# A change to a kernel

A Trainium2 kernel in raw Bass. Each change is traced through the code before it is run; then its result is given, and at the end why.

## The inputs

From the reference program:

~~~python
kernel_name = 'mk_hybrid_d2_jaxref_r8_38f5f3'
~~~

The reference program's inputs, by name, type and shape:

~~~text
L0_attn_a_x: float32 [4, 512, 128]
L0_attn_a_Q: float32 [64, 128, 16]
L0_attn_a_K: float32 [64, 128, 16]
L0_attn_a_V: float32 [64, 128, 16]
L0_attn_a_W: float32 [128, 64, 16]
L0_attn_b_gain: float32 []
L0_attn_b_w_q: float32 [128, 128]
L0_attn_b_w_k: float32 [128, 128]
L0_attn_b_w_v: float32 [128, 128]
L0_attn_b_w_o: float32 [128, 128]
L0_ffn_Wqkv: float32 [6, 128, 3072]
L0_ffn_q_scale: float32 [6, 64]
L0_ffn_k_scale: float32 [6, 64]
L0_ffn_Wo: float32 [6, 1024, 128]
L0_ffn_ln_g: float32 [6, 128]
L0_ffn_ln_b: float32 [6, 128]
L0_ffn_W1: float32 [6, 128, 682]
L0_ffn_b1: float32 [6, 682]
L0_ffn_W2: float32 [6, 341, 128]
L0_ffn_b2: float32 [6, 128]
L1_attn_a_w_qkv: float32 [128, 384]
L1_attn_a_w_out: float32 [128, 128]
L1_attn_a_b_out: float32 [128]
L1_attn_b_W: float32 [128, 128]
L1_attn_b_proj: float32 [128]
L1_attn_b_concat_w: float32 [128, 256]
L1_attn_b_concat_b: float32 [128]
L1_ffn_w_gate: float32 [16, 128]
L1_ffn_w1_e: float32 [16, 64, 128]
L1_ffn_w3_e: float32 [16, 64, 128]
L1_ffn_w2_e: float32 [16, 128, 64]
L1_ffn_w1_s: float32 [128, 128]
L1_ffn_w3_s: float32 [128, 128]
L1_ffn_w2_s: float32 [128, 128]
~~~

## The kernel

This version passes the check below. Parts that the changes do not touch are left out, as marked.

~~~python
from contextlib import ExitStack
import numpy as np
import concourse.bass as bass
from concourse import mybir
F32 = mybir.dt.float32
BF16 = mybir.dt.bfloat16
ALU = mybir.AluOpType
ACT = mybir.ActivationFunctionType
AX = mybir.AxisListType
P = 128
D = 128
B, S = 4, 512
TPB = S // P
NT = B * TPB
NEG = -1.0e30
LN_EPS = 1e-5
def wait(eng, sem, value):
    if isinstance(value, int) and value <= 0:
        return
    eng.wait_ge(sem, value)
def slot(t):
    return (t // TPB) * (TPB + 1) + t % TPB + 1
class Pool_:
    def __init__(self, nc, ctx, tag):
        self.nc, self.ctx, self.tag = nc, ctx, tag
    def sb(self, name, shape, dt=F32):
        return self.ctx.enter_context(self.nc.sbuf_tensor(f"{self.tag}_{name}", shape, dt))
    def ps(self, name, shape, dt=F32):
        return self.ctx.enter_context(self.nc.psum_tensor(f"{self.tag}_{name}", shape, dt))
    def sem(self, name):
        return self.ctx.enter_context(self.nc.semaphore(f"{self.tag}_{name}"))
def layernorm(nc, tag, src, dst):
    with ExitStack() as ctx:
        new = Pool_(nc, ctx, tag)
        stats = new.sb("stats", [P, NT, 6])
        mean_var = new.sb("mean_var", [P, NT, 2])
        log_var = new.sb("log_var", [P, NT])
        rstd = new.sb("rstd", [P, NT])
        stats_ready, moments_ready, eps_added, rstd_ready, centred, dve_chain = (
            new.sem(n) for n in ("stats", "moments", "eps_added", "rstd_ready", "centred", "chain"))
        block = ctx.enter_context(nc.Block())
        @block.vector
        def _(dve):
            for t in range(NT):
                dve.bn_stats(stats[:, t, :], src[:, slot(t), :]).then_inc(stats_ready, 1)
            for t in range(NT):
                dve.wait_ge(stats_ready, t + 1)
                dve.bn_aggr(mean_var[:, t, :], stats[:, t, :]).then_inc(moments_ready, 1)
            dve.wait_ge(moments_ready, NT)
            dve.tensor_scalar(log_var[:, :], mean_var[:, :, 1], LN_EPS, None, ALU.add).then_inc(eps_added, 1)
            dve.wait_ge(rstd_ready, 2)
            for t in range(NT):
                dve.tensor_scalar(dst[:, slot(t), :], src[:, slot(t), :], mean_var[:, t, 0:1],
                                  rstd[:, t:t + 1], ALU.subtract, ALU.mult).then_inc(centred, 1)
        @block.scalar
        def _(act):
            act.wait_ge(eps_added, 1)
# ... lines 58 to 63 stand in the diff
KEYS = WINDOW + P
WINDOWS = P // WINDOW
SEEN = 2 * WINDOW
PAIRS = HEADS // 2
FF_CHUNKS = [(0, 128), (128, 128), (256, FF - 256)]
def rotary_base():
# ... lines 70 to 74 left out
    base = ((half + np.float32(0.4 * DH)) / np.float32(1.4 * DH)).astype(np.float32)
    scale = (base[None, :] ** ((t - S // 2) / (WINDOW // 2))[:, None]).astype(np.float32)
    scale = np.concatenate([scale, scale], -1)
    cos, sin = np.cos(freqs), np.sin(freqs)
# ... lines 79 to 103 stand in the diff
    with ExitStack() as ctx:
        new = Pool_(nc, ctx, tag)
        w_qk = new.sb("w_qk", [P, 2, 2 * INNER])
        w_v = new.sb("w_v", [P, 2, INNER])
        w_o = new.sb("w_o", [P, PAIRS, D])
# ... lines 109 to 115 left out
        centre = new.sb("centre", [P, P])
# ... lines 117 to 121 left out
        R = new.sb("R", [P, B, S + 1])
# ... lines 123 to 140 left out
        rstd = new.sb("rstd", [P, S])
# ... lines 142 to 145 left out
        ps_s = new.ps("ps_s", [P, 1024])
        ps_m = [new.ps(f"ps_m{n}", [P, 512]) for n in range(2)]
# ... lines 148 to 156 stand in the diff
         o_ready, y_full, x1_ready) = (new.sem(n) for n in (
             "s_full", "max_ready", "diff_ready", "exp_ready", "sum_ready", "inv_ready", "p_ready", "pT_full",
             "pT_ready", "pv_done", "o_ready", "y_full", "x1_ready"))
        (cen_full, msq_ready, var_full, mlog_ready, rstd_ready, xg_ready, xn_ready, g_full, gelu_ready, u_full,
# ... lines 161 to 166 stand in the diff
                self.s, self.k, n = s, k, TPB * s + k
                self.i, self.a, self.o, self.w, self.p = n, n - 1, n - 2, n - 3, k % 2
                self.front, self.attend, self.out, self.add = (0 <= n - lag < STEPS for lag in range(4))
                self.m = s - 1 if k == 3 else s - 2
                self.mlp = 0 <= self.m < SUPER
                self.ws = s if k == 3 else s - 1
# ... lines 173 to 211 left out
                def copy(q, row, w, at, n):
                    for u in range(2):
                        sp.dma_start(values[SEEN * u + at:SEEN * u + at + n, p, w, :],
                                     v_rows[row:row + n, q, u, :]).then_inc(done, 16)
# ... lines 216 to 249 left out
        def _(pool):
# ... lines 251 to 315 left out
            def step(t):
# ... lines 317 to 326 left out
                if t.front:
# ... lines 328 to 330 left out
                    norm_qk(i, 1)
            pool.wait_ge(base_loaded, 48)
# ... lines 333 to 343 stand in the diff
                tab = table[:, s // B, k, 2 * g:2 * g + 2, :]
                cos = tab[:, 0, :].unsqueeze(1).to_broadcast([P, HEADS, DH])
                wait(dve, squared, 4 * i + 2 * g + 2)
                wait(dve, summed, 2 * i + g)
                dve.tensor_tensor(cos_part[:, :].rearrange("p (h e) -> p h e", e=DH),
                                  ps_f[:, :].rearrange("p (h e) -> p h e", e=DH), cos, ALU.mult)
# ... lines 350 to 369 left out
            def shifted_logits(a, pa):
                bank = ps_s[:, :].rearrange("p (c k) -> p c k", k=SEEN)
# ... lines 372 to 391 left out
            def step(t):
# ... lines 393 to 424 left out
                for e in exits(s, k):
                    at = slot(TPB * (e % B))
                    wait(dve, exit_full, e - SUPER + 5)
                    for n in range(2):
                        dims = slice(DH * n, DH * n + DH)
                        last = dve.tensor_tensor(
# ... lines 431 to 436 stand in the diff
        @block.scalar
        def _(act):
            def square(i, c):
                wait(act, proj_full, 4 * i + c + 1)
                wait(act, sumsq_ready, 2 * i + c // 2)
                act.activation(squares[:, c % 2, :], ps_f[:, 512 * (c % 2):512 * (c % 2) + 512],
                               ACT.Square).then_inc(squared, 1)
# ... lines 444 to 457 left out
            def step(t):
# ... lines 459 to 501 left out
                if t.front:
# ... lines 503 to 507 left out
                    act.activation(v_rows[:, p, :, :].rearrange("p u x -> p (u x)"), ps_f[:, :],
                                   ACT.Copy).then_inc(v_ready, 1)
                if t.attend:
                    wait(act, diff_ready, a + 1)
                    act.activation(probs[:, 1 - p, :, :], probs[:, 1 - p, :, :], ACT.Exp).then_inc(exp_ready, 1)
                if t.mlp and k == 0:
# ... lines 514 to 519 stand in the diff
        @block.tensor
        def _(pe):
            def project(s, k, c):
                i = TPB * s + k
                pe.matmul(ps_f[:, 512 * (c % 2):512 * (c % 2) + 512], R[:, s % B, P * k:P * k + P],
                          w_qk[:, s % 2, 512 * c:512 * c + 512], start=True, stop=True).then_inc(proj_full, 1)
# ... lines 526 to 533 left out
            def scores(a, j):
                pa, bank = j % 2, ps_s[:, :].rearrange("p (h x) -> p h x", h=2)
# ... lines 536 to 540 left out
                for c in range(PAIRS):
                    for w in range(WINDOWS):
                        q = slice(WINDOW * w, WINDOW * w + WINDOW)
                        for h in range(2):
                            rows = slice(DH * h, DH * h + DH)
                            at = P * pa + WINDOW * (w - 1)
# ... lines 547 to 576 left out
            def step(t):
# ... lines 578 to 662 left out
                for e in exits(s, k):
                    wait(pe, x_ready, B + e + 1)
                    wait(pe, v_ready, STEPS)
                    wait(pe, added, e - SUPER + 4)
                    for n in range(2):
                        for j in range(TPB):
# ... lines 669 to 679 stand in the diff
    with ExitStack() as ctx:
        new = Pool_(nc, ctx, tag)
        banks = [new.ps(f"bank{b}", [P, TPB, P]) for b in range(B)]
        turned, copied = new.sem("turned"), new.sem("copied")
        block = ctx.enter_context(nc.Block())
        @block.tensor
        def _(pe):
            for b in range(B):
                for j in range(TPB):
                    last = pe.transpose(banks[b][:, j, :], Y[:, slot(TPB * b + j), :], ident[:, :])
                last.then_inc(turned, 1)
        @block.vector
        def _(dve):
# ... lines 693 to 764 stand in the diff
        neg_max = new.sb("neg_max", [P, 2, 2])
        row_sum = new.sb("row_sum", [P, 2, 2])
# ... lines 767 to 769 left out
        oT = new.sb("oT", [P, S])
        ps_x = new.ps("ps_x", [P, 512])
# ... lines 772 to 781 stand in the diff
        block = ctx.enter_context(nc.Block())
        class Now:
            def __init__(self, i):
                self.i, self.a, self.o = i, i - 1, i - 2
                self.front = i < STEPS
                self.out = 2 <= i
            def has(self, slot):
# ... lines 789 to 795 left out
        def _(sp):
            def load(i, p):
                done = (w_loaded0, w_loaded1)[p]
                sp.dma_start(w_pair[:, p, :, :], dram["a_qkv"][i % PAIRS]).then_inc(done, 16)
            def load_out(i, p):
                done = (out_loaded0, out_loaded1)[p]
# ... lines 802 to 831 stand in the diff
                    wait(dve, s_full, 2 * u + h + 1)
                    wait(dve, exp_ready, 2 * (u - 2) + h + 1)
                    dve.tensor_reduce(neg_max[:, t % 2, h:h + 1], ps_s[t % 2][h][:, 0:cols(t)], AX.X, ALU.max,
                                      negate=True).then_inc(max_ready, 1)
            def normalize(a, t):
# ... lines 837 to 841 left out
                for h in range(2):
                    dve.tensor_scalar(probs[:, t % TPB, h, 0:cols(t)], probs[:, t % TPB, h, 0:cols(t)],
# ... lines 844 to 851 stand in the diff
                    if s.has(t - 1):
                        normalize(a, t - 1)
                    if s.front and t == 1:
                        wait(dve, k_full, i + 1)
                        wait(dve, s_full, 2 * TPB * (i - 1))
                        dve.tensor_copy(kT[:, p, :], ps_x[:, :]).then_inc(k_ready, 1)
                    if s.front and t == 2:
                        wait(dve, v_full, i + 1)
                        wait(dve, pv_done, TPB * (i - 1))
                        dve.tensor_copy(v[:, p, :, :], ps_x[:, :].rearrange("p (j e) -> p j e", e=P)).then_inc(v_ready, 1)
                    if s.out and t == 3:
                        wait(dve, z_full, o + 1)
                        tiles = X[:, 5 * (o // PAIRS) + 1:5 * (o // PAIRS) + 5, :]
                        wait(dve, x_added, o)
# ... lines 866 to 871 stand in the diff
            def exp(a, t):
                u = TPB * a + t
                for h in range(2):
# ... lines 875 to 877 left out
                    act.activation(probs[:, t, h, 0:cols(t)], ps_s[t % 2][h][:, 0:cols(t)], ACT.Exp,
# ... lines 879 to 887 left out
            def step(s, p):
                i, a, o = s.i, s.a, s.o
                for t in range(TPB):
# ... lines 891 to 894 left out
                    if s.front and t == 0:
                        wait(act, q_full, i + 1)
                        wait(act, s_full, 2 * TPB * (i - 1))
                        act.activation(qT[:, p, :], ps_x[:, :], ACT.Copy, scale=1.0 / P).then_inc(q_ready, 1)
                    if s.out and t == 2:
# ... lines 900 to 905 stand in the diff
            def scores(a, p, t):
                u = TPB * a + t
                if t == 0:
                    wait(pe, q_ready, a + 1)
                    wait(pe, k_ready, a + 1)
# ... lines 911 to 927 left out
            def weigh_values(a, p, t):
# ... lines 929 to 931 left out
                if k == 0:
                    wait(pe, o_ready, (a if t == 0 else a - 1))
                    wait(pe, v_ready, (a + 1 if t == 0 else a))
                for c in range(k + 1):
                    for h in range(2):
                        last = pe.matmul(ps_o[DH * h:DH * h + DH, P * k:P * k + P], v[:, p, c, DH * h:DH * h + DH],
                                         probsT[:, t % 2, h, P * c:P * c + P], start=(c == 0), stop=(c == k))
# ... lines 939 to 944 stand in the diff
                    if s.has(t - 2):
                        turn(a, t - 2)
                    if s.has(t - 3):
# ... lines 948 to 965 stand in the diff
                        wait(pe, (out_loaded0, out_loaded1)[p], 16 * (o // 2 + 1))
                        wait(pe, o_ready, o + 1)
                        wait(pe, v_ready, i + 1 if s.front else STEPS)
                        wait(pe, x_added, o)
                        for t_ in range(TPB):
# ... lines 971 to 977 stand in the diff
def block_diagonal(pool, tile_, size, done, inside, outside):
# ... lines 979 to 981 left out
    pool.affine_select(out=tile_, in_=tile_, compare_op=ALU.is_ge, fill=outside, base=0,
# ... lines 983 to 986 left out
def channel_attention(nc, tag, X, Y, ident, dram):
    GROUPS = TPB * 2 * HEADS
    MIX = 0.5 / np.sqrt(0.5)
    with ExitStack() as ctx:
        new = Pool_(nc, ctx, tag)
        YT = new.sb("YT", [P, NT, P])
# ... lines 993 to 1012 left out
        made = new.sem("made")
# ... lines 1014 to 1019 left out
        block = ctx.enter_context(nc.Block())
        SCALE = float(1.0 / np.sqrt(np.float32(S)))
        @block.gpsimd
        def _(pool):
            block_diagonal(pool, block_mask[:, :, :], HD_B, made, 0.0, NEG)
# ... lines 1025 to 1065 left out
        def _(act):
            for b in range(B):
                act.wait_ge(qkv_full, b + 1)
                for bank in range(2):
                    last = act.activation(sq[:, 512 * bank:512 * bank + 512],
                                          ps_qk[:, 2 * bank:2 * bank + 2, :, :].rearrange("p j w d -> p (j w d)"),
                                          ACT.Square)
                last.then_inc(squared, 1)
                act.wait_ge(summed, b + 1)
                act.activation(ss[:, :], ss[:, :], ACT.Sqrt).then_inc(rooted, 1)
                act.activation(vT[:, :], ps_v[:, :], ACT.Copy).then_inc(v_ready, 1)
                act.wait_ge(max_ready, b + 1)
                act.activation(probs[:, :], logits[:, :], ACT.Exp, bias=neg_max[:, 0:1],
                               accum_out=row_sum[:, 0:1]).then_inc(exp_ready, 1)
                act.wait_ge(o_full, b + 1)
                act.activation(oT[:, :], ps_o[:, :], ACT.Copy).then_inc(o_ready, 1)
# ... lines 1082 to 1106 left out
        new = Pool_(nc, ctx, tag)
# ... lines 1108 to 1112 left out
        (loaded, squared, summed, rooted, chain, scaled, turned) = (new.sem(n) for n in (
            "loaded", "squared", "summed", "rooted", "chain", "scaled", "turned"))
        block = ctx.enter_context(nc.Block())
        @block.sync
        def _(sp):
            sp.dma_start(w[:, :, :], dram["b_w"].rearrange("n o e -> o n e")).then_inc(loaded, 16)
            sp.dma_start(gain[:, :], dram["b_gain"].partition_broadcast(P)).then_inc(loaded, 16)
        @block.scalar
        def _(act):
            act.wait_ge(summed, 1)
            act.activation(norm[:, :], norm[:, :], ACT.Sqrt).then_inc(rooted, 1)
# ... lines 1124 to 1143 left out
        def _(pe):
            pe.wait_ge(scaled, 4)
            for n in range(4):
                last = pe.transpose(ps_w[:, n, :], w[:, n, :], ident[:, :])
            last.then_inc(turned, 1)
HALF_WIN, WIN = 32, 64
# ... lines 1150 to 1152 left out
def window_attention(nc, tag, X, Y, ident, identb, dram):
    SPAN = S + 2 * HALF_WIN
# ... lines 1155 to 1158 left out
    QUAD, WIDTH = 4, 2 * (DH_W + 1)
    HALF = HEADS // 2
    with ExitStack() as ctx:
        new = Pool_(nc, ctx, tag)
        padded = new.sb("padded", [P, B, SPAN])
# ... lines 1164 to 1182 left out
        oT = new.sb("oT", [P, P])
        ps_s = new.ps("ps_s", [P, QUAD, 512])
# ... lines 1185 to 1198 stand in the diff
            def __init__(self, n):
                self.a, self.o, self.w = n, n - 1, n - 2
                self.attend, self.out, self.add = n < NT, 0 <= n - 1 < NT, 0 <= n - 2 < NT
                self.b = n // TPB + 1
                self.q = n % TPB == 0 and self.b < B
                self.k = n % TPB == 1 and self.b < B
# ... lines 1205 to 1214 left out
        def _(sp):
            sp.dma_start(w_qkv[:, :, :].rearrange("p a d -> p (a d)"), dram["w_qkv"]).then_inc(w_loaded, 16)
            sp.dma_start(w_out[:, :], dram["w_out"]).then_inc(out_loaded, 16)
            sp.dma_start(bias[:, :], dram["w_bias"].partition_broadcast(P)).then_inc(out_loaded, 16)
        @block.gpsimd
        def _(pool):
# ... lines 1221 to 1266 left out
            def step(t):
# ... lines 1268 to 1288 left out
                if t.add:
                    wait(pool, out_loaded, 32)
                    pool.tensor_tensor(X[:, slot(w), :], X[:, slot(w), :], bias[:, :], ALU.add).then_inc(biased, 1)
            run(step)
        @block.vector
        def _(dve):
            for r in range(QUAD):
# ... lines 1296 to 1305 stand in the diff
            dve.memset(values[0:LOCAL, :, :, :, DH_W:DH_W + 1], 1.0).then_inc(placed, 1)
            dve.memset(values[LOCAL:KEYS_W, :, :, :, WIDTH - 1:WIDTH], 1.0).then_inc(placed, 1)
# ... lines 1308 to 1342 left out
        def _(act):
# ... lines 1344 to 1347 left out
            def copy_k(b):
                wait(act, k_full, b + 1)
                wait(act, s_full, 2 * TPB * (b - 1))
                act.activation(kT[:, b % 2, HALF_WIN:HALF_WIN + S], ps_p[:, :], ACT.Copy).then_inc(k_ready, 1)
            def copy_pT(o, h):
                wait(act, pT_full, 2 * o + h + 1)
                wait(act, pv_done, o - 1)
                act.activation(probsT[:, o % 2, HALF * h:HALF * h + HALF, :].rearrange("p h t -> p (h t)"),
                               ps_t[0:KEYS_W, :], ACT.Copy).then_inc(pT_ready, 1)
            def exp(a, h):
# ... lines 1358 to 1367 stand in the diff
            act.activation(vg[LOCAL:KEYS_W, :, :, :].rearrange("p b h e -> p (b h e)"), ps_o[LOCAL:KEYS_W, :],
                           ACT.Copy).then_inc(vg_ready, 1)
# ... lines 1370 to 1394 left out
        def _(pe):
# ... lines 1396 to 1408 left out
            def scores(a, h):
# ... lines 1410 to 1428 left out
                for m in range(QUAD):
                    for c in range(BLOCKS_W):
                        block_ = slice(HALF_WIN * c, HALF_WIN * c + HALF_WIN)
                        at = P * j + HALF_WIN * c
# ... lines 1433 to 1444 left out
            def weigh_values(o):
                for x in range(HEADS):
                    for c in range(BLOCKS_W):
                        block_ = slice(HALF_WIN * c, HALF_WIN * c + HALF_WIN)
                        last = pe.matmul(ps_o[block_, WIDTH * x:WIDTH * x + WIDTH], probsT[:, o % 2, x, block_],
# ... lines 1450 to 1461 stand in the diff
            for b in range(B):
                tokens = padded[:, b, HALF_WIN:HALF_WIN + S].rearrange("p (g x) -> p g x", x=WIN)[:, :, 0]
                last = pe.matmul(ps_o[LOCAL:KEYS_W, P * b:P * b + P], tokens, w_qkv[:, 2, :], start=True, stop=True,
                                 tile_position=(0, LOCAL))
            last.then_inc(vg_full, 1)
            pe.wait_ge(made, MADE)
            pe.wait_ge(quartered, QUAD)
# ... lines 1469 to 1511 left out
EXPERTS, EXPERT_FF, GROUPS, TOP_GROUPS, TOP_K = 16, 64, 4, 2, 4
PER_GROUP = EXPERTS // GROUPS
BLOCKS = EXPERTS + 2
WIDE = BLOCKS * EXPERT_FF
# ... lines 1516 to 1523 left out
        new = Pool_(nc, ctx, tag)
        YT = new.sb("YT", [P, NT, P])
# ... lines 1526 to 1544 left out
        normed = Normed(nc, new, X, Y, ident, [ps_t[0], ps_t[1], ps_out[1], ps_u[1]],
                        lambda b: [(YT[:, TPB * b:TPB * b + TPB, :].rearrange("p j t -> p (j t)"), slice(0, P))])
        (made, gate_full, scored, chain, combined) = (new.sem(n) for n in (
            "made", "gate_full", "scored", "chain", "combined"))
# ... lines 1549 to 1551 left out
        block = ctx.enter_context(nc.Block())
# ... lines 1553 to 1714 left out
        new = Pool_(nc, ctx, tag)
        YT = new.sb("YT", [P, NT, P])
# ... lines 1717 to 1737 left out
        block = ctx.enter_context(nc.Block())
        CHAIN = 11
        @block.sync
        def _(sp):
            sp.dma_start(w[:, :], dram["t_w"]).then_inc(loaded, 16)
            sp.dma_start(proj[:, :], dram["t_proj"].partition_broadcast(P)).then_inc(loaded, 16)
            sp.dma_start(w_cat[:, :, :], dram["t_cat"].rearrange("(a p) h -> p a h", p=P)).then_inc(loaded, 16)
            sp.dma_start(bias[:, :], dram["t_bias"].partition_broadcast(P)).then_inc(loaded, 16)
# ... lines 1746 to 1785 left out
        def _(act):
            for j in range(TPB):
                act.wait_ge(h_full, j + 1)
                act.activation(hp[:, :, :], ps_h[:, :, :], ACT.Tanh).then_inc(tanh_ready, 1)
                act.wait_ge(max_ready, j + 1)
                act.activation(prob[:, 0, 0:2], score[:, 0:2], ACT.Exp, bias=neg_max[:, 0:1],
                               accum_out=total[:, 0:1])
                act.activation(prob[:, 0, 2:3], score[:, 2:3], ACT.Copy, scale=0.0)
                act.activation(prob[:, 1, :], score[:, :], ACT.Exp, bias=neg_max[:, 1:2],
                               accum_out=total[:, 1:2]).then_inc(exp_ready, 1)
                act.wait_ge(biased, j + 1)
                act.activation(res[:, :, :], res[:, :, :], ACT.Tanh).then_inc(out_ready, 1)
# ... lines 1798 to 1816 left out
        new = Pool_(nc, ctx, "load")
        loaded, made = new.sem("loaded"), new.sem("made")
        block = ctx.enter_context(nc.Block())
        @block.sync
        def _(sp):
            for b in range(B):
                sp.dma_start(X[:, 5 * b + 1:5 * b + 5, :],
                             dram["x"][b].rearrange("(j p) d -> p j d", p=P)).then_inc(loaded, 16)
            sp.wait_ge(loaded, 16 * B)
            w_gate, w_g, w_u, w_d, weights_loaded = moe
            sp.dma_start(w_gate[:, :], dram["m_gate"]).then_inc(weights_loaded, 16)
            sp.dma_start(w_g[:, :], dram["m_g"]).then_inc(weights_loaded, 16)
            sp.dma_start(w_u[:, :], dram["m_u"]).then_inc(weights_loaded, 16)
            sp.dma_start(w_d[:, :, :], dram["m_d"].rearrange("(c p) d -> p c d", p=P)).then_inc(weights_loaded, 16)
        @block.gpsimd
        def _(pool):
            pool.memset(ident[:, :], 0.0).then_inc(made, 1)
            pool.wait_ge(made, 1)
            pool.affine_select(out=ident[:, :], in_=ident[:, :], compare_op=ALU.not_equal, fill=1.0, base=0,
                               pattern=[[-1, P]], channel_multiplier=1).then_inc(made, 1)
            pool.wait_ge(made, 2)
            pool.tensor_copy(identb[:, :], ident[:, :])
        @block.vector
        def _(dve):
            for b in range(B):
                dve.memset(X[:, 5 * b, :], 0.0)
# ... lines 1843 to 1845 left out
        block = ctx.enter_context(nc.Block())
        @block.sync
        def _(sp):
            for b in range(B):
                sp.dma_start(out[b].rearrange("(j p) d -> p j d", p=P),
                             X[:, 5 * b + 1:5 * b + 5, :]).then_inc(stored, 16)
            sp.wait_ge(stored, 16 * B)
# ... lines 1853 to 1881 left out
def build(nc, dram, out):
    with ExitStack() as ctx:
        new = Pool_(nc, ctx, "all")
        X = new.sb("X", [P, B * (TPB + 1), D])
        Y = new.sb("Y", [P, B * (TPB + 1), D])
        ident = new.sb("ident", [P, P])
        identb = new.sb("identb", [P, P], BF16)
        table = new.sb("table", [P, DEPTH, TPB, 4, DH])
        moe = (new.sb("m_gate", [P, EXPERTS]), new.sb("m_g", [P, WIDE]), new.sb("m_u", [P, WIDE]),
               new.sb("m_d", [P, CHUNKS * TURNS, D]), new.sem("m_loaded"))
        load_stream(nc, dram, X, ident, identb, moe)
        with ExitStack() as zero_ctx:
            block = zero_ctx.enter_context(nc.Block())
            @block.gpsimd
            def _(pool):
                for b in range(B):
# ... lines 1898 to 1910 stand in the diff
            elif stage == "window":
                window_attention(nc, stage, X, Y, ident, identb, dram)
            elif stage.startswith("moe"):
                experts(nc, stage, X, Y, ident, dram, moe)
            elif stage == "attn_t":
                time_attention(nc, stage, X, Y, ident, dram)
# ... lines 1917 to 1921 left out
        block = ctx.enter_context(nc.Block())
        @block.gpsimd
        def _(pool):
            pool.sem_clear(range(ids[0], ids[-1] + 1))
# ... lines 1926 to 1945 left out
    arrays, dram = {}, {}
# ... lines 1947 to 1949 left out
        dram[name] = nc.dram_tensor(f"in_{name}", v.shape, _mybir.dt.from_np(v.dtype), kind="ExternalInput").ap()
# ... lines 1951 to 1954 left out
~~~

## The check

Each version is built for the chip and then run in the instruction-level simulator with its race detector on. The run must end, and the outputs must be finite and agree with the reference within bounds. A version can fail by a data race, a semaphore race, a deadlock, NaN or inf, wrong values, a read of memory that it has not written, or a refusal by the build. The simulator fills memory that was never written with NaN and refuses most reads of bytes that still belong to an earlier tile.

## Change 1, to the kernel above

~~~diff
--- before.py
+++ after.py
@@ -58,6 +58,63 @@
             act.activation(rstd[:, :], log_var[:, :], ACT.Ln).then_inc(rstd_ready, 1)
             act.wait_ge(rstd_ready, 1)
             act.activation(rstd[:, :], rstd[:, :], ACT.Exp, scale=-0.5).then_inc(rstd_ready, 1)
+class Normed:
+    def __init__(self, nc, new, X, Y, ident, banks, outs, copied=None):
+        self.X, self.Y, self.ident, self.banks, self.outs = X, Y, ident, banks, outs
+        self.stats = new.sb("n_stats", [P, NT, 6])
+        self.mean_var = new.sb("n_mean_var", [P, NT, 2])
+        self.log_var = new.sb("n_log_var", [P, NT])
+        self.rstd = new.sb("n_rstd", [P, NT])
+        (self.measured, self.moments, self.eps_added, self.logged, self.rstd_ready, self.centred, self.turned,
+         own) = (new.sem(n) for n in ("n_measured", "n_moments", "n_eps_added", "n_logged", "n_rstd_ready",
+                                      "n_centred", "n_turned", "n_copied"))
+        self.copied = own if copied is None else copied
+    def vector(self, dve):
+        def measure(b):
+            for t in range(TPB * b, TPB * b + TPB):
+                dve.bn_stats(self.stats[:, t, :], self.X[:, slot(t), :]).then_inc(self.measured, 1)
+            for t in range(TPB * b, TPB * b + TPB):
+                dve.wait_ge(self.measured, t + 1)
+                dve.bn_aggr(self.mean_var[:, t, :], self.stats[:, t, :]).then_inc(self.moments, 1)
+            dve.wait_ge(self.moments, TPB * b + TPB)
+            tiles = slice(TPB * b, TPB * b + TPB)
+            dve.tensor_scalar(self.log_var[:, tiles], self.mean_var[:, tiles, 1], LN_EPS, None,
+                              ALU.add).then_inc(self.eps_added, 1)
+        def centre(b):
+            dve.wait_ge(self.rstd_ready, b + 1)
+            for t in range(TPB * b, TPB * b + TPB):
+                dve.tensor_scalar(self.Y[:, slot(t), :], self.X[:, slot(t), :], self.mean_var[:, t, 0:1],
+                                  self.rstd[:, t:t + 1], ALU.subtract, ALU.mult).then_inc(self.centred, 1)
+        measure(0)
+        for b in range(1, B):
+            measure(b)
+            centre(b - 1)
+        centre(B - 1)
+    def scalar(self, act):
+        def factors(b):
+            tiles = slice(TPB * b, TPB * b + TPB)
+            act.wait_ge(self.eps_added, b + 1)
+            act.activation(self.log_var[:, tiles], self.log_var[:, tiles], ACT.Ln).then_inc(self.logged, 1)
+            act.wait_ge(self.logged, b + 1)
+            act.activation(self.rstd[:, tiles], self.log_var[:, tiles], ACT.Exp, scale=-0.5).then_inc(self.rstd_ready, 1)
+        def copy(b):
+            act.wait_ge(self.turned, b + 1)
+            for dst, rows in self.outs(b):
+                last = act.activation(dst, self.banks[b][rows, :], ACT.Copy)
+            last.then_inc(self.copied, 1)
+        factors(0)
+        factors(1)
+        for b in range(2, B):
+            factors(b)
+            copy(b - 2)
+        copy(B - 2)
+        copy(B - 1)
+    def tensor(self, pe):
+        for b in range(B):
+            pe.wait_ge(self.centred, TPB * b + TPB)
+            for j in range(TPB):
+                last = pe.transpose(self.banks[b][:, P * j:P * j + P], self.Y[:, slot(TPB * b + j), :], self.ident[:, :])
+            last.then_inc(self.turned, 1)
 DEPTH, HEADS, DH, WINDOW = 6, 16, 64, 32
 INNER = HEADS * DH
 FF = int(D * 4 * 2 / 3)
@@ -79,25 +136,6 @@
     sin = np.concatenate([-sin[:, :DH // 2], sin[:, DH // 2:]], -1)
     tab = np.stack([cos * scale * 8.0, sin * scale * 8.0, cos / scale, sin / scale], 1)
     return np.ascontiguousarray(tab.reshape(TPB, P, 4, DH).transpose(1, 0, 2, 3)).astype(np.float32)
-def rotary_tables(nc, tag, table, dram):
-    with ExitStack() as ctx:
-        new = Pool_(nc, ctx, tag + "_rot")
-        base = new.sb("base", [P, TPB, 4, DH])
-        scales = new.sb("scales", [P, DEPTH, 4, DH])
-        loaded, built = new.sem("loaded"), new.sem("built")
-        block = ctx.enter_context(nc.Block())
-        @block.sync
-        def _(sp):
-            sp.dma_start(base[:, :, :, :], dram["rotary"]).then_inc(loaded, 16)
-            sp.dma_start(scales[:, :, :, :].rearrange("p l a e -> p (l a e)"),
-                         dram["qk_scales"].partition_broadcast(P)).then_inc(loaded, 16)
-        @block.vector
-        def _(dve):
-            dve.wait_ge(loaded, 32)
-            for l in range(DEPTH):
-                for j in range(TPB):
-                    dve.tensor_tensor(table[:, l, j, :, :], base[:, j, :, :], scales[:, l, :, :],
-                                      ALU.mult).then_inc(built, 1)
 def ffn_stack(nc, tag, X, Y, table, ident, identb, dram):
     SUPER = DEPTH * B
     STEPS = SUPER * TPB
@@ -148,9 +186,9 @@
         base_loaded, wqkv_loaded, wo_loaded, w12_loaded, spread0, spread1, const_ready = (
             new.sem(n) for n in ("base_loaded", "wqkv_loaded", "wo_loaded", "w12_loaded", "spread0", "spread1",
                                  "const_ready"))
-        (entered, x_ready, proj_full, squared, rotated, summed, sumsq_ready, clamped, logged,
+        (x_ready, proj_full, squared, rotated, summed, sumsq_ready, clamped, logged,
          rn_ready, qk_ready, qT_full, kT_full, qT_ready, kT_ready, v_full, v_ready) = (new.sem(n) for n in (
-             "entered", "x_ready", "proj_full", "squared", "rotated", "summed", "sumsq_ready",
+             "x_ready", "proj_full", "squared", "rotated", "summed", "sumsq_ready",
              "clamped", "logged", "rn_ready", "qk_ready", "qT_full", "kT_full", "qT_ready", "kT_ready", "v_full",
              "v_ready"))
         (s_full, max_ready, diff_ready, exp_ready, sum_ready, inv_ready, p_ready, pT_full, pT_ready, pv_done,
@@ -161,6 +199,8 @@
          hid_ready, down_full, exit_full, added) = (new.sem(n) for n in (
              "cen_full", "msq_ready", "var_full", "mlog_ready", "rstd_ready", "xg_ready", "xn_ready", "g_full",
              "gelu_ready", "u_full", "hid_ready", "down_full", "exit_full", "added"))
+        normed = Normed(nc, new, X, Y, ident, [ps_s[:, 0:512], ps_s[:, 512:1024], ps_m[0][:, :], ps_m[1][:, :]],
+                        lambda b: [(R[0:DH, b, 0:S], slice(0, DH)), (R[DH:P, b, 1:S + 1], slice(DH, P))], x_ready)
         block = ctx.enter_context(nc.Block())
         class Now:
             def __init__(self, s, k):
@@ -333,11 +373,6 @@
             run(step)
         @block.vector
         def _(dve):
-            for b in range(B):
-                wait(dve, entered, b + 1)
-                bank = (ps_s[:, 0:512], ps_s[:, 512:1024], ps_m[0][:, :], ps_m[1][:, :])[b]
-                dve.tensor_copy(R[0:DH, b, 0:S], bank[0:DH, :])
-                dve.tensor_copy(R[DH:P, b, 1:S + 1], bank[DH:P, :]).then_inc(x_ready, 1)
             def turn_pairs(s, k, g):
                 i = TPB * s + k
                 src = ps_f[:, :].rearrange("p (h a e) -> p h a e", a=2, e=DH // 2)
@@ -431,6 +466,7 @@
                             X[:, at:at + TPB, dims], X[:, at:at + TPB, dims],
                             ps_f[:, 512 * n:512 * n + 512].rearrange("p (j d) -> p j d", d=D)[:, :, dims], ALU.add)
                     last.then_inc(added, 1)
+            normed.vector(dve)
             dve.wait_ge(const_ready, CONSTS)
             dve.wait_ge(base_loaded, 48)
             run(step)
@@ -514,6 +550,7 @@
                     gelu(m, 0)
                     gelu(m, 1)
             act.preload_act_table_set("natural_log_exp_and_others")
+            normed.scalar(act)
             act.wait_ge(base_loaded, 48)
             act.wait_ge(const_ready, CONSTS)
             run(step)
@@ -669,11 +706,7 @@
                             at = 512 * n + P * j
                             last = pe.transpose(ps_f[:, at:at + P], R[:, e % B, P * j + n:P * j + n + P], ident[:, :])
                     last.then_inc(exit_full, 1)
-            for b in range(B):
-                bank = (ps_s[:, 0:512], ps_s[:, 512:1024], ps_m[0][:, :], ps_m[1][:, :])[b]
-                for j in range(TPB):
-                    last = pe.transpose(bank[:, P * j:P * j + P], Y[:, slot(TPB * b + j), :], ident[:, :])
-                last.then_inc(entered, 1)
+            normed.tensor(pe)
             pe.wait_ge(const_ready, CONSTS)
             run(step)
 def transpose_stream(nc, tag, Y, YT, ident):
@@ -693,72 +726,16 @@
             for b in range(B):
                 dve.wait_ge(turned, b + 1)
                 dve.tensor_copy(YT[:, TPB * b:TPB * b + TPB, :], banks[b][:, :, :]).then_inc(copied, 1)
-class Normed:
-    def __init__(self, nc, new, X, Y, ident, banks, outs):
-        self.X, self.Y, self.ident, self.banks, self.outs = X, Y, ident, banks, outs
-        self.stats = new.sb("n_stats", [P, NT, 6])
-        self.mean_var = new.sb("n_mean_var", [P, NT, 2])
-        self.log_var = new.sb("n_log_var", [P, NT])
-        self.rstd = new.sb("n_rstd", [P, NT])
-        (self.measured, self.moments, self.eps_added, self.logged, self.rstd_ready, self.centred, self.turned,
-         self.copied) = (new.sem(n) for n in ("n_measured", "n_moments", "n_eps_added", "n_logged", "n_rstd_ready",
-                                              "n_centred", "n_turned", "n_copied"))
-        self.copies = len(outs(0))
-    def vector(self, dve):
-        def measure(b):
-            for t in range(TPB * b, TPB * b + TPB):
-                dve.bn_stats(self.stats[:, t, :], self.X[:, slot(t), :]).then_inc(self.measured, 1)
-            for t in range(TPB * b, TPB * b + TPB):
-                dve.wait_ge(self.measured, t + 1)
-                dve.bn_aggr(self.mean_var[:, t, :], self.stats[:, t, :]).then_inc(self.moments, 1)
-            dve.wait_ge(self.moments, TPB * b + TPB)
-            tiles = slice(TPB * b, TPB * b + TPB)
-            dve.tensor_scalar(self.log_var[:, tiles], self.mean_var[:, tiles, 1], LN_EPS, None,
-                              ALU.add).then_inc(self.eps_added, 1)
-        def centre(b):
-            dve.wait_ge(self.rstd_ready, b + 1)
-            for t in range(TPB * b, TPB * b + TPB):
-                dve.tensor_scalar(self.Y[:, slot(t), :], self.X[:, slot(t), :], self.mean_var[:, t, 0:1],
-                                  self.rstd[:, t:t + 1], ALU.subtract, ALU.mult).then_inc(self.centred, 1)
-        measure(0)
-        for b in range(1, B):
-            measure(b)
-            centre(b - 1)
-        centre(B - 1)
-    def scalar(self, act):
-        def factors(b):
-            tiles = slice(TPB * b, TPB * b + TPB)
-            act.wait_ge(self.eps_added, b + 1)
-            act.activation(self.log_var[:, tiles], self.log_var[:, tiles], ACT.Ln).then_inc(self.logged, 1)
-            act.wait_ge(self.logged, b + 1)
-            act.activation(self.rstd[:, tiles], self.log_var[:, tiles], ACT.Exp, scale=-0.5).then_inc(self.rstd_ready, 1)
-        def copy(b):
-            act.wait_ge(self.turned, b + 1)
-            for dst, rows in self.outs(b):
-                act.activation(dst, self.banks[b][rows, :], ACT.Copy).then_inc(self.copied, 1)
-        factors(0)
-        factors(1)
-        for b in range(2, B):
-            factors(b)
-            copy(b - 2)
-        copy(B - 2)
-        copy(B - 1)
-    def tensor(self, pe):
-        for b in range(B):
-            pe.wait_ge(self.centred, TPB * b + TPB)
-            for j in range(TPB):
-                last = pe.transpose(self.banks[b][:, P * j:P * j + P], self.Y[:, slot(TPB * b + j), :], self.ident[:, :])
-            last.then_inc(self.turned, 1)
-def causal_attention(nc, tag, X, Y, ident, identb, dram):
+def causal_attention(nc, tag, X, Y, table, ident, identb, dram):
     STEPS = B * PAIRS
     with ExitStack() as ctx:
         new = Pool_(nc, ctx, tag)
         YT = new.sb("YT", [P, NT, P])
-        transpose_stream(nc, tag + "_turn", Y, YT, ident)
+        base = new.sb("base", [P, TPB, 4, DH])
+        scales = new.sb("scales", [P, DEPTH, 4, DH])
         w_pair = new.sb("w_pair", [P, 2, 3, P])
         w_out = new.sb("w_out", [P, 2, P])
         causal = new.sb("causal", [P, P], BF16)
-        tokens = new.sb("tokens", [P, 2, TPB, P])
         qT = new.sb("qT", [P, 2, S])
         kT = new.sb("kT", [P, 2, S])
         v = new.sb("v", [P, 2, TPB, P])
@@ -772,10 +749,12 @@
         ps_s = [[new.ps(f"ps_s{n}{h}", [P, 512]) for h in range(2)] for n in range(2)]
         ps_pT = [new.ps(f"ps_pT{h}", [P, 512]) for h in range(2)]
         ps_o = new.ps("ps_o", [P, 512])
-        w_loaded0, w_loaded1, out_loaded0, out_loaded1, made = (
-            new.sem(n) for n in ("w_loaded0", "w_loaded1", "out_loaded0", "out_loaded1", "made"))
-        (tok_ready, q_full, k_full, v_full, q_ready, k_ready, v_ready) = (new.sem(n) for n in (
-            "tok_ready", "q_full", "k_full", "v_full", "q_ready", "k_ready", "v_ready"))
+        normed = Normed(nc, new, X, Y, ident, [bank[:, :] for pair in ps_s for bank in pair],
+                        lambda b: [(YT[:, TPB * b:TPB * b + TPB, :].rearrange("p j t -> p (j t)"), slice(0, P))])
+        w_loaded0, w_loaded1, out_loaded0, out_loaded1, rot_loaded, made, built = (
+            new.sem(n) for n in ("w_loaded0", "w_loaded1", "out_loaded0", "out_loaded1", "rot_loaded", "made", "built"))
+        (q_full, k_full, v_full, q_ready, k_ready, v_ready) = (new.sem(n) for n in (
+            "q_full", "k_full", "v_full", "q_ready", "k_ready", "v_ready"))
         (s_full, max_ready, exp_ready, inv_ready, p_ready, pT_full, pT_ready, pv_done, o_ready, z_full,
          x_added) = (new.sem(n) for n in ("s_full", "max_ready", "exp_ready", "inv_ready", "p_ready", "pT_full",
                                           "pT_ready", "pv_done", "o_ready", "z_full", "x_added"))
@@ -802,30 +781,28 @@
                 sp.dma_start(w_out[:, p, :], dram["a_out"][i % PAIRS]).then_inc(done, 16)
             load(0, 0)
             load(1, 1)
-            load_out(0, 0)
-            load_out(1, 1)
-            with sp.Fori(1, STEPS // 2) as two_steps:
-                i = 2 * two_steps
-                sp.wait_ge(v_full, i - 1)
-                load(i, 0)
-                sp.wait_ge(v_full, i)
-                load(i + 1, 1)
-                sp.wait_ge(z_full, i - 1)
-                load_out(i, 0)
-                sp.wait_ge(z_full, i)
-                load_out(i + 1, 1)
+            sp.dma_start(base[:, :, :, :], dram["rotary"]).then_inc(rot_loaded, 16)
+            sp.dma_start(scales[:, :, :, :].rearrange("p l a e -> p (l a e)"),
+                         dram["qk_scales"].partition_broadcast(P)).then_inc(rot_loaded, 16)
+            for j in range(STEPS):
+                if j + 2 < STEPS:
+                    sp.wait_ge(v_full, j + 1)
+                    load(j + 2, j % 2)
+                wait(sp, z_full, j - 1)
+                load_out(j, j % 2)
         @block.gpsimd
         def _(pool):
             pool.memset(causal[:, :], 0.0).then_inc(made, 1)
             pool.wait_ge(made, 1)
             pool.affine_select(out=causal[:, :], in_=causal[:, :], compare_op=ALU.is_ge, fill=NEG, base=0,
                                pattern=[[-1, P]], channel_multiplier=1).then_inc(made, 1)
+            pool.wait_ge(rot_loaded, 32)
+            for l in range(DEPTH):
+                for j in range(TPB):
+                    pool.tensor_tensor(table[:, l, j, :, :], base[:, j, :, :], scales[:, l, :, :],
+                                       ALU.mult).then_inc(built, 1)
         @block.vector
         def _(dve):
-            def copy_tokens(i, p):
-                wait(dve, v_full, i - 1)
-                at = TPB * (i // PAIRS)
-                dve.tensor_copy(tokens[:, p, :, :], YT[:, at:at + TPB, :]).then_inc(tok_ready, 1)
             def row_max(a, t):
                 u = TPB * a + t
                 for h in range(2):
@@ -844,8 +821,6 @@
                                       inv_sum[:, t % 2, h:h + 1], None, ALU.mult).then_inc(p_ready, 1)
             def step(s, p):
                 i, a, o = s.i, s.a, s.o
-                if s.front:
-                    copy_tokens(i, p)
                 for t in range(TPB):
                     if s.has(t):
                         row_max(a, t)
@@ -866,6 +841,7 @@
                         dve.scalar_tensor_tensor(out=tiles, in0=ps_x[:, :].rearrange("p (j e) -> p j e", e=P),
                                                  scalar=1.0 / HEADS, in1=tiles,
                                                  op0=ALU.mult, op1=ALU.add).then_inc(x_added, 1)
+            normed.vector(dve)
             run(step)
         @block.scalar
         def _(act):
@@ -900,6 +876,7 @@
                         wait(act, pv_done, TPB * o + TPB)
                         wait(act, z_full, o)
                         act.activation(oT[:, :], ps_o[:, :], ACT.Copy).then_inc(o_ready, 1)
+            normed.scalar(act)
             run(step)
         @block.tensor
         def _(pe):
@@ -939,6 +916,8 @@
                 last.then_inc(pv_done, 1)
             def step(s, p):
                 i, a, o = s.i, s.a, s.o
+                at = TPB * (min(i, STEPS - 1) // PAIRS)
+                tokens = YT[:, at:at + TPB, :]
                 for t in range(TPB):
                     if s.has(t):
                         scores(a, 1 - p, t)
@@ -948,18 +927,17 @@
                         weigh_values(a, 1 - p if t == 3 else p, t - 3)
                     if s.front and t == 0:
                         wait(pe, (w_loaded0, w_loaded1)[p], 16 * (i // 2 + 1))
-                        wait(pe, tok_ready, i + 1)
                         wait(pe, x_added, i - 2)
-                        pe.matmul(ps_x[:, :], w_pair[:, p, 0, :], tokens[:, p, :, :], start=True,
+                        pe.matmul(ps_x[:, :], w_pair[:, p, 0, :], tokens, start=True,
                                   stop=True).then_inc(q_full, 1)
                     if s.front and t == 1:
                         wait(pe, q_ready, i + 1)
-                        pe.matmul(ps_x[:, :], w_pair[:, p, 1, :], tokens[:, p, :, :], start=True,
+                        pe.matmul(ps_x[:, :], w_pair[:, p, 1, :], tokens, start=True,
                                   stop=True).then_inc(k_full, 1)
                     if s.front and t == 2:
                         wait(pe, k_ready, i + 1)
                         for j in range(TPB):
-                            last = pe.matmul(ps_x[:, P * j:P * j + P], tokens[:, p, j, :], w_pair[:, p, 2, :],
+                            last = pe.matmul(ps_x[:, P * j:P * j + P], YT[:, at + j, :], w_pair[:, p, 2, :],
                                              start=True, stop=True)
                         last.then_inc(v_full, 1)
                     if s.out and t == 3:
@@ -971,7 +949,9 @@
                             last = pe.matmul(ps_x[:, P * t_:P * t_ + P], oT[:, P * t_:P * t_ + P], w_out[:, p, :],
                                              start=True, stop=True)
                         last.then_inc(z_full, 1)
+            normed.tensor(pe)
             pe.wait_ge(made, 2)
+            pe.wait_ge(normed.copied, B)
             run(step)
 HD_B = D // HEADS
 MP_EPS = 1e-4
@@ -1185,14 +1165,16 @@
         ps_t = new.ps("ps_t", [P, 1024])
         ps_p = new.ps("ps_p", [P, 512])
         ps_o = new.ps("ps_o", [P, 512])
-        w_loaded, out_loaded, made, quartered, padding, placed, turned, entered, vg_full, vg_ready = (new.sem(n) for n in (
-            "w_loaded", "out_loaded", "made", "quartered", "padding", "placed", "turned", "entered", "vg_full", "vg_ready"))
+        w_loaded, out_loaded, made, quartered, padding, placed, vg_full, vg_ready = (new.sem(n) for n in (
+            "w_loaded", "out_loaded", "made", "quartered", "padding", "placed", "vg_full", "vg_ready"))
         (q_full, k_full, q_ready, k_ready, kg_ready, quad_ready, v_full, v_ready, vg_placed) = (new.sem(n) for n in (
             "q_full", "k_full", "q_ready", "k_ready", "kg_ready", "quad_ready", "v_full", "v_ready", "vg_placed"))
         (s_full, max_ready, diff_ready, exp_ready, pT_full, pT_ready, pv_done, inv_ready, parts_ready, summed,
          oT_full, oT_ready, out_full, biased, x_added) = (new.sem(n) for n in (
              "s_full", "max_ready", "diff_ready", "exp_ready", "pT_full", "pT_ready", "pv_done", "inv_ready",
              "parts_ready", "summed", "oT_full", "oT_ready", "out_full", "biased", "x_added"))
+        normed = Normed(nc, new, X, Y, ident, [ps_s[:, b, :] for b in range(B)],
+                        lambda b: [(padded[:, b, HALF_WIN:HALF_WIN + S], slice(0, P))])
         block = ctx.enter_context(nc.Block())
         MADE = 20
         class Now:
@@ -1296,10 +1278,7 @@
                 rows = slice(HALF_WIN * r, HALF_WIN * r + HALF_WIN)
                 dve.tensor_copy(quarter[rows, :, :], identb[rows, rows].unsqueeze(1).to_broadcast(
                     [HALF_WIN, BLOCKS_W, HALF_WIN])).then_inc(quartered, 1)
-            dve.wait_ge(padding, 2)
-            for b in (0, 2):
-                dve.wait_ge(turned, b + 1)
-                dve.tensor_copy(padded[:, b, HALF_WIN:HALF_WIN + S], ps_s[:, b, :]).then_inc(entered, 1)
+            normed.vector(dve)
             for p in range(2):
                 dve.memset(values[:, p, :, :, :], 0.0).then_inc(placed, 1)
             dve.wait_ge(placed, 2)
@@ -1358,10 +1337,7 @@
                 wait(act, diff_ready, 2 * a + h + 1)
                 x = probs[:, a % 2, HALF * h:HALF * h + HALF, :].rearrange("p h x -> p (h x)")
                 act.activation(x, x, ACT.Exp).then_inc(exp_ready, 1)
-            act.wait_ge(padding, 2)
-            for b in (1, 3):
-                act.wait_ge(turned, b + 1)
-                act.activation(padded[:, b, HALF_WIN:HALF_WIN + S], ps_s[:, b, :], ACT.Copy).then_inc(entered, 1)
+            normed.scalar(act)
             copy_q(0)
             copy_k(0)
             act.wait_ge(vg_full, 1)
@@ -1450,12 +1426,10 @@
                                          values[:, o % 2, c, x, :], start=True, stop=True,
                                          tile_position=(0, HALF_WIN * c))
                 last.then_inc(pv_done, 1)
-            for b in range(B):
-                for j in range(TPB):
-                    last = pe.transpose(ps_s[:, b, P * j:P * j + P], Y[:, slot(TPB * b + j), :], ident[:, :])
-                last.then_inc(turned, 1)
+            normed.tensor(pe)
             pe.wait_ge(w_loaded, 16)
-            pe.wait_ge(entered, B)
+            pe.wait_ge(padding, 2)
+            pe.wait_ge(normed.copied, B)
             project_q(0)
             pe.wait_ge(q_ready, 1)
             project_k(0)
@@ -1898,13 +1872,11 @@
                     pool.memset(Y[:, 5 * b, :], 0.0)
         for stage in STAGES:
             clear_semaphores(nc)
-            if not stage.startswith("moe"):
+            if stage in ("attn_b", "attn_t"):
                 layernorm(nc, stage + "_norm", X, Y)
             if stage == "attn_a":
-                causal_attention(nc, stage, X, Y, ident, identb, dram)
+                causal_attention(nc, stage, X, Y, table, ident, identb, dram)
             elif stage.startswith("ffn"):
-                if stage == "ffn0":
-                    rotary_tables(nc, stage, table, dram)
                 ffn_stack(nc, stage, X, Y, table, ident, identb, dram)
             elif stage == "attn_b":
                 channel_attention(nc, stage, X, Y, ident, dram)
~~~

### Trace

1. The diff in order.
   - `Normed` moves up. It gains `copied=None`, increments `copied` once per `copy(b)`, and loses `self.copies`.
   - `rotary_tables` goes.
   - ffn: `entered` goes. `Normed` uses `ps_s` halves, `ps_m[0]` and `ps_m[1]`, and ACT now writes R and increments `x_ready`. The DVE copies and PE transposes are replaced.
   - `transpose_stream` is not called in causal attention. `base` and `scales` come in, `tokens` and `tok_ready` go, and `Normed` uses the four `ps_s` banks.
   - The SP weight loop is unrolled, and Pool builds `table`.
   - `copy_tokens` goes, and PE reads YT directly without `wait(pe, tok_ready, i + 1)`.
   - window: `turned` and `entered` go, `Normed` uses `ps_s`, and PE takes the `padding` wait.
   - build: layernorm runs only for `attn_b` and `attn_t`, and `table` is passed to causal attention.

2. `Normed` order. DVE runs measure(0), measure(1), centre(0), measure(2), centre(1), measure(3), centre(2), centre(3). ACT runs factors 0, 1, 2, copy 0, factors 3, copy 1, 2, 3. factors(1) needs `eps_added` 2, which measure(1) gives before centre(0). centre(0) needs `rstd_ready` 1, from factors(0). copy(0) needs `turned` 1, from PE after `centred` 4. The last trip needs `centred` 16, which centre(3) supplies. There is no cycle. The Ln result passes through `logged` before the Exp.

3. Does one increment for two ffn copies leave R[0:DH] open? ACT issues the half 0:64 and then the half 64:128, with `x_ready` on the second. The Trainium skill (PSUM page) gives the ACT queue as strict FIFO. The removed DVE pair had this same shape. The rows and columns written are those written before: 0:S and 1:S+1.

4. Can ffn reuse `ps_s` or `ps_m` before the ACT copies? `normed.scalar(act)` precedes `run(step)` on ACT. The first scores need q and k derived from `squared`, an ACT increment in `run`. That increment comes after all four copies in ACT order. Later `x_ready` increments come after MLP work that includes ACT's gelu, so the first B increments precede them. PE's own waits on `x_ready` inside `step`, the one for the exits apart, are in lines left out.

5. Causal SP loop. j=0: `v_full` 1, load(2,0), then load_out(0,0) with no z wait. j=2: `v_full` 3, load(4,0), `z_full` 1, load_out(2,0), so z of o=0 is finished with slot 0. j=31: no load, `z_full` 30, load_out(31,1), so z of o=29 is finished. z for o=j-2 happens in step j and needs load_out(j-2), already issued. `v_full` j+2 needs load(j+1), issued at trip j-1. No two DMAs on one slot semaphore are in flight together. `rot_loaded` has two DMAs and is waited at the full 32, so both have landed.

6. Table and space. Pool multiplies fp32 SBUF operands, with no PSUM involved. It writes 24 slices inside the causal block, and the ffn stage that reads them is a later block. The stage list is left out. In causal SBUF, `base` adds 4096 B, `scales` 6144 B and the statistics 640 B, while `tokens` gives back 4096 B. That is small growth with no total available. PSUM is `ps_x` 1, `ps_s` 4, `ps_pT` 2, `ps_o` 1, in all 8 banks.

7. Causal YT. PE waits `normed.copied` for 4 before `run(step)`, so YT is written and the `ps_s` banks are read out before scores. `at` runs 0, 4, 8, 12 for i//8, and `min(i, 31)` keeps the two tail trips inside 16 tiles.

8. What else did `tok_ready` carry? `copy_tokens(i, p)` stood at the top of DVE step i. Its increment i+1 therefore followed everything in DVE step i-1, including `dve.tensor_copy(v[:, p, :, :], ps_x[:, :]...).then_inc(v_ready, 1)` at t==2. The PE wait before the q matmul thus also protected `ps_x` against that reader. The remaining waits there are `w_loaded` and `wait(pe, x_added, i - 2)`.

9. Trip i=0: PE writes q to `ps_x`, waits `q_ready` 1, writes k, waits `k_ready` 1, writes v and increments `v_full` to 1. DVE then reads `ps_x` into v and gives `v_ready` 1. At t==3 `s.out` is false, so PE has no `v_ready` wait there.

10. Trip i=1, t=0: a=0, so PE issues scores(0, 0), whose printed waits are `q_ready` 1 and `k_ready` 1, both already met. Work for slots -2 and -3 would belong to a=-1 and does not exist. Then `w_loaded1` 16 comes from the prologue load, and `x_added` -1 is skipped by `value <= 0`. The q matmul with `start=True` writes all 512 columns of `ps_x`. Is it behind DVE's v copy? DVE's `row_max(0, 0)` follows that copy, but PE waits on nothing from it. The first `wait(pe, v_ready, a + 1)` is in weigh_values for k=0, at t==3 of this trip. Nothing printed orders the two. Lines 911 to 927 could hold further score waits; the reuse waits for `ps_s` at u=0 would have no predecessor.

11. Other trips. i=2: turn(slot -2) handles tile 2 of a=0, whose probabilities DVE normalizes at t==3 of step 1, after the v copy of t==2. That closes it, provided turn waits for those probabilities as its role requires. i=3: `x_added` 1 comes from DVE step 2 at t==3, after its v copy. i=16: `x_added` 14 comes from step 15 likewise. i=31: `x_added` 29 comes from step 30. Only i=1 stays exposed.

12. The exposed pair is a TensorE write and a VectorE read of one bank and all quadrants. The Trainium skill (PSUM page) says that such a pair at once raises a collision, and that a different address in the bank does not help. Here even the addresses coincide.

13. Window. ACT writes padded[:, b, 32:544], and PE alone now waits `padding` 2. Whether Pool's two increments cover only the margins is in lines left out. PE waits `normed.copied` 4 before projecting, so the interior and `ps_s` are ordered. ACT's later copies follow its own normed work.

14. `self.copies` goes, and the body of `experts` is largely left out; nothing printed uses it. The sole out in that stage gives one increment per b, as before.

15. Ranking: the missing order between the v copy of step 0 and the q matmul of step 1 on `ps_x` is a printed, unconditional gap, early in the first attention stage. The window margins and `copies` rest on unseen lines. The forecast is a data race on `ps_x`, with damaged v values as its possible consequence.

Verdict before the run: it fails with a data race (chance of passing: 13 in 100).

### Result

The version failed with a data race.

~~~text
PsumBankConflict: PSUM bank conflict (core 0): DVE READ(attn_a_ps_x) and the earlier PE WRITE(attn_a_ps_x) both use PSUM bank 0, partitions 0-31, and nothing orders them: the earlier instruction is PE instruction #27 and engine DVE is only synchronized with PE instructions through #22.
Prior Instruction I-4208 :  PE Matmult wait:S[attn_a_w_loaded1]>=16 out=[dt.float32@attn_a_ps_x_set:[[512, 128], [1, 512]]] in=[dt.float32@attn_a_YT_set:[[2048, 128], [1, 512]], dt.float32@attn_a_w_pair_set+384:[[768, 128], [1, 128]]] start_tensor_calc=True stop_tensor_calc=True tile_size=(128, 128) tile_position=(0, 0)  update:S[attn_a_q_full]++1
Current Instruction I-367 : DVE TensorCopy wait:S[attn_a_v_full]>=1 out=[dt.float32@attn_a_v_set:[[1024, 128], [1, 512]]] in=[dt.float32@attn_a_ps_x_set:[[512, 128], [1, 512]]]  update:S[attn_a_v_ready]++1
~~~

## Trying a fix

Steps 8 to 10 of the trace found this fault. The message's earlier PE Matmult, #27, is the q matmul of trip 1. The DVE TensorCopy waiting `attn_a_v_full` 1 is trip 0's v copy. The repair supplies PE's missing wait for `v_ready` to reach `i`.

~~~diff
--- before.py
+++ after.py
@@ -929,4 +929,5 @@
                         wait(pe, (w_loaded0, w_loaded1)[p], 16 * (i // 2 + 1))
                         wait(pe, x_added, i - 2)
+                        wait(pe, v_ready, i)
                         pe.matmul(ps_x[:, :], w_pair[:, p, 0, :], tokens, start=True,
                                   stop=True).then_inc(q_full, 1)
~~~

The v copy of trip i-1 raises `v_ready` to i, so each q matmul now follows the last v read of `ps_x`; trip 0 skips the wait. No cycle appears: that copy needs `v_full` i and `pv_done` 4*(i-2), both from PE work issued earlier, and the removed `tok_ready` wait already implied the same order. No memory or semaphore is added. The remaining risk is a fault hidden later, such as the window's moved `padding` wait, which rests on left-out lines. Chance of passing: 86 in 100.

The patched version passed the check.

The run confirms that the added wait closes the race, and the check found no second fault behind it; the patched version was not run on a chip. The patch cures the fault. It gives up only the overlap of trip 1's q matmul with trip 0's v copy: `x_added` already orders trips 3 and later, and trip 2 likely has its order through `turn`, whose lines are left out. No printed line shows another place to mend.

## Why change 1 failed

The deciding rule is on the Trainium skill's PSUM page: TensorE and VectorE may not touch the same bank and quadrant at once. Before the change, `tok_ready` protected `ps_x`. DVE raised it for step i at the top of that step, behind step i-1's v copy, and PE waited for it before the q matmul.

A chip could give wrong results. The page reports an error status and wrong data for colliding readers, and even without a collision the `start=True` write can replace v before it is copied.

The trace in hindsight. The forecast was right. Step 8 decided it by finding the second order that `tok_ready` carried, and steps 9 and 10 ran it to i=1. The result settles step 10's doubt about the omitted lines of `scores`: no wait there orders the matmul behind the copy. Step 11's clearing of i=2 rests on an omitted wait in `turn`; the repair's wait covers that trip in any case. Steps 4, 13 and 14 also leaned on left-out lines; the patched version keeps the window, ffn and `self.copies` edits unchanged, and the check raised nothing there.

To carry over. When a staging copy and its semaphore are removed because the consumer can read the source directly, list what the producing engine had finished before that increment, and check that every access of a reused buffer which that increment covered is still ordered before the next conflicting access, by another wait or by a chain of waits. In PSUM that holds for the whole bank and quadrant, not only for the same addresses. Test the first trips, where a remaining wait with a value of zero or below is skipped.
